# A change to a kernel

A Trainium2 kernel in raw Bass. Each change is traced through the code before it is run; then its result is given, and at the end why.

## The inputs

From the reference program:

~~~python
kernel_name = 'mk_audio_tower_d2_tok_audfeat256_r4_0c0dd4'
~~~

The reference program's inputs, by name, type and shape:

~~~text
x: float32 [64, 375, 16]
L0_tok_W: float32 [64, 256]
L0_tok_b: float32 [64]
L0_tok_gamma: float32 [64]
L0_tok_beta: float32 [64]
L0_attn_Wq: float32 [64, 64]
L0_attn_Wk: float32 [32, 64]
L0_attn_Wv: float32 [32, 64]
L0_attn_Wo: float32 [64, 64]
L0_ffn_gate_w: float32 [64, 8]
L0_ffn_gate_b: float32 [8]
L0_ffn_W1: float32 [8, 64, 128]
L0_ffn_b1: float32 [8, 128]
L0_ffn_W2: float32 [8, 128, 64]
L0_ffn_b2: float32 [8, 64]
L1_attn_x_mix: float32 [6, 64]
L1_attn_W_r: float32 [64, 64]
L1_attn_W_k: float32 [64, 64]
L1_attn_W_v: float32 [64, 64]
L1_attn_W_o: float32 [64, 64]
L1_attn_A_w: float32 [64, 64]
L1_attn_B_w: float32 [64, 64]
L1_attn_b_w: float32 [64]
L1_attn_A_a: float32 [64, 64]
L1_attn_B_a: float32 [64, 64]
L1_attn_b_a: float32 [64]
L1_attn_A_g: float32 [64, 128]
L1_attn_B_g: float32 [128, 64]
L1_attn_k_k: float32 [64]
L1_attn_k_a: float32 [64]
L1_attn_r_k: float32 [64]
L1_attn_gn_w: float32 [64]
L1_attn_gn_b: float32 [64]
L1_ffn_route_id: int32 [64]
L1_ffn_Wi: float32 [128, 64]
L1_ffn_bi: float32 [128]
L1_ffn_Wr: float32 [2, 16, 128, 128]
L1_ffn_br: float32 [2, 16, 128]
L1_ffn_Ws: float32 [2, 1, 128, 128]
L1_ffn_bs: float32 [2, 1, 128]
L1_ffn_Wo: float32 [64, 128]
L1_ffn_bo: float32 [64]
~~~

## The kernel

This version passes the check below. Parts that the changes do not touch are left out, as marked.

~~~python
import numpy as np
import concourse.bass as bass
from concourse import mybir
from contextlib import ExitStack
B, S_IN, F_IN = 64, 375, 16
PATCH, STRIDE, D = 16, 8, 64
T = (S_IN - PATCH) // STRIDE + 1
NH, NKV, HD = 8, 4, 8
E, HID = 8, 128
NR = 16
NL = 2
C = 4
PP = B // 2 // C
W = PP * T
LEVELS = (2, 4, 8, 16)
DECAY = -0.6065306597126334
SS_SCALE = 2.0 ** 20
NEG = -1.0e30
GROUPS = [
    [("tokA", 64), ("tokB", 64), ("mean", 128), ("vecs", 32)],
    [("wq", 128), ("wqr", 128), ("wk", 128), ("wkr", 128), ("wv", NKV * HD), ("cosq", T), ("sinq", T),
     ("cosk", T), ("sink", T), ("headmask", NH), ("identf", 128), ("identd", T), ("wo", 128)],
    [("gw", E), ("gb", E), ("tri", E * E), ("b1", E), ("w1", E * HID), ("w2", E * D), ("b2", 128)],
    [("Wr", 128), ("Wk", 128), ("Wvf", 128), ("Wvt", 64), ("Aw", 128), ("Bw", 128), ("Aa", 128), ("Ba", 128),
     ("Ag", 128), ("Bg", 64), ("Wo", 128), ("reset", W), ("mask4", 4 * T), ("maskL", T), ("negm1", T),
     ("negm1T", T), ("eye2", 2 * T), ("levels", len(LEVELS) * T), ("row32", 1)],
    [("Wi", 128), ("Ws", NL * 128), ("WoT", 64), ("Rb", NL * 128)],
]
COL, GROUP_OF, N_CONST = {}, {}, 0
GROUP_RANGE = []
# ... lines 31 to 37 left out
VECS = ["tok_b", "gamma", "beta", "b_w", "b_a", "k_k", "k_a", "r_k", "gn_w", "gn_b", "bi", "bo",
        "eps_ln", "eps_gn", "zero", "ten_ln2", "mix0", "mix1", "mix2", "mix3", "mix4", "mix5", "eidx", "shared",
        "cw_mid", "cw_low", "rb_mid", "rb_low"]
ARENA = 25 * W
H_, N_ = 0, W
def slot(i):
    return i * W
QBD_, KX_, VD_ = 5 * W, 8 * W, 16 * W
PB_ = VD_ + PP * 2 * NKV * 18
PT_ = PB_ + 512
XT_ = PT_ + 512
CH = T // 1 + 1
M4_, L_, TT_, X_, VT_, KR_ = slot(11), slot(9), slot(3), slot(10), slot(17), slot(1)
U_, Y_ = slot(1), slot(5)
WG1_ = slot(19)
CW_ = slot(13) + 160
SEMS = """rb_steps r_steps g_steps cst0 cst1 cst2 cst3 cst4 cst_bf ids psum0 init oneka rb_split
# ... lines 55 to 61 left out
kk bt0 bt tk kp kt kr1 krr bon0 bon_mm bon vt_mm vt
m_mm m_ev l_ev lv1 tt1 x_mm x_ev t_mm t_ev u_mm u_ev y_mm2 y_ev z_mm z_ev w_mm sa o_mm o_ev
gn_a gn_b2 gn_g ro_mm h3 f_mm f_relu r_mm r_relu fo_mm fo out_done""".split()
LNS = ["lt", "l1", "l2", "l3", "gn", "l4"]
SEMS += [f"x{c}" for c in range(C)] + [f"wg{l}_{c}" for l in range(NL) for c in range(C)]
def norm_steps(k):
    return [("mean", k, 0.6), ("var", k, 0.6)]
STEPS = [("tok", 0, 1.3)] + norm_steps(0) + norm_steps(1) + [("q", 0, 1.2), ("k", 0, 1.2), ("v", 0, 1.6)]
# ... lines 70 to 74 left out
STEPS += norm_steps(3) + [("rk", 0, 1.2), ("vw", 0, 1.2), ("aw", 0, 1.2), ("ab", 0, 0.6), ("gh", 0, 1.2), ("gg", 0, 0.6),
                          ("kk", 0, 0.6), ("vt", 0, 1.2), ("bon", 0, 0.6), ("m", 0, 2.5), ("m", 1, 2.5)]
# ... lines 77 to 80 left out
def schedule():
    keyed, at = [], 0.0
    for n, (name, i, us) in enumerate(STEPS):
        for c in range(C):
            keyed.append((at + SKEW[c], n, c, name, i))
        at += us
    return [(name, i, c) for _, _, c, name, i in sorted(keyed)]
SKEW = (0.0, 0.0, 0.0, 0.0)
ORDER = schedule()
COUNT = {}
for _name, _i, _c in ORDER:
    COUNT[_name, _i, _c] = 1 + sum(1 for key in COUNT if key[0] == _name)
def audio_tower(nc, xT, consts, masks_bf, route, wr, out):
    fp32, bf16, i32 = mybir.dt.float32, mybir.dt.bfloat16, mybir.dt.int32
    ALU, ACT, AX = mybir.AluOpType, mybir.ActivationFunctionType, mybir.AxisListType
    ctx = ExitStack()
    with ctx:
        def sb(name, shape, dt):
            return ctx.enter_context(nc.sbuf_tensor(name, shape, dt))
        sem = {n: ctx.enter_context(nc.semaphore(n)) for n in SEMS}
        K = sb("K", [128, N_CONST], fp32)
        KB = sb("KB", [128, 128 + T + E * 128], bf16)
# ... lines 103 to 105 left out
        rtmp = sb("rtmp", [1, 4, B], fp32)
# ... lines 107 to 113 left out
        WsI = sb("WsI", [128, NL * 128], fp32)
        PS = ctx.enter_context(nc.psum_tensor("PS", [128, 2 * C, 512], fp32))
        def k(name, lo=0, hi=None, p0=0, p1=128):
            o, w = COL[name]
            return K[p0:p1, o + lo:o + (w if hi is None else hi)]
        def vec(name):
            o = COL["vecs"][0] + VECS.index(name)
            return K[:, o:o + 1]
        def a(c, off, n=W, p0=0, p1=128):
            return arena[p0:p1, c, off:off + n]
        def pair(ap, t=T):
            return ap.rearrange("q (p t) -> q p t", t=t)
        def bank(c, b, n=W, lo=0, p0=0, p1=128):
            return PS[p0:p1, 2 * c + b, lo:lo + n]
        def both(c, n=W):
            return PS[:, 2 * c:2 * c + 2, 0:n]
        def over_pairs(ap, n=PP):
            return ap.unsqueeze(1).broadcast_to([ap.shape[0], n, ap.shape[1]])
        def half(c, off, j, lo, n, rows=T):
            return arena[64 * j:64 * j + rows, c, off + lo:off + lo + n]
        def halves(ap):
            return ap.rearrange("q (b w) -> q b w", b=2)
        def to_bank(c, b, n, j, i, rows):
            return PS[64 * j:64 * j + rows, 2 * c + b, n * i:n * i + n]
        def part_bf(c, i):
            return a(c, slot(i), W // 2).bitcast(bf16)
        identb, maskb, selb = KB[:, 0:128], KB[:, 128:128 + T], KB[:, 128 + T:]
        LN_EXP = "natural_log_exp_and_others"
        NORM_SLOTS = {p: (slot(2), slot(3)) for p in LNS}
        NORM_SLOTS["gn"] = (slot(10), slot(17))
        MW = 2 * T
        block = ctx.enter_context(nc.Block())
        @block.sync
        def _(sp):
            def load_consts(g):
                lo, hi = GROUP_RANGE[g]
                sp.dma_start(K[:, lo:hi], consts[:, lo:hi]).then_inc(sem[f"cst{g}"], 16)
            load_consts(0)
            for c in range(C):
                sp.dma_start(a(c, XT_, 2 * PP * CH), xT[:, c, :]).then_inc(sem[f"x{c}"], 16)
                if c == 0:
                    load_consts(1)
                    sp.dma_start(KB[:], masks_bf).then_inc(sem["cst_bf"], 16)
            sp.dma_start(rid[:], route[0:1, :]).then_inc(sem["ids"], 16)
            sp.dma_start(ridb[:], route[0:1, :].broadcast_to([3 * (NR + 1), B])).then_inc(sem["ids"], 16)
            for g in (2, 3, 4):
                load_consts(g)
            sp.wait_ge(sem["r_id"], 1)
            for l in range(NL):
                for c in range(C):
                    if l == 1:
                        sp.wait_ge(sem["h1"], c + 1)
                    for j in range(2):
                        for i in range(PP):
                            b = 32 * j + PP * c + i
                            e = sp.value_load(ride[0:1, b:b + 1], min_val=0, max_val=NR)
                            n = PP * j + i
                            dst = WG0[:, 2 * PP * c + n, :] if l == 0 else a(c, WG1_ + 128 * n, 128)
                            sp.dma_start(dst, wr[:, bass.ds(e * 128 + l * (NR + 1) * 128, 128)]).then_inc(
                                sem[f"wg{l}_{c}"], 16)
            for c in range(C):
                sp.wait_ge(sem["fo"], c + 1)
                sp.dma_start(out[:, c * W:(c + 1) * W], a(c, slot(6))).then_inc(sem["out_done"], 16)
            sp.wait_ge(sem["out_done"], 16 * C)
        @block.gpsimd
        def _(pool):
            g = nc.gpsimd
            for c in range(C):
                g.memset(a(c, QBD_, 3 * W), 0.0)
                g.memset(a(c, VD_, PP * 2 * NKV * 18 + 512), 0.0).then_inc(sem["init"], 1)
            pool.wait_ge(sem["cst4"], 16)
            pool.wait_ge(sem["cst1"], 16)
            for l in range(NL):
                g.tensor_tensor(WsI[:, 128 * l:128 * l + 128], k("Ws", 128 * l, 128 * l + 128), k("identf"),
                                ALU.add).then_inc(sem["wsI"], 1)
            for name, i, c in ORDER:
                n = COUNT[name, i, c]
                if name == "q":
                    pool.wait_ge(sem["q_mul"], n)
                    g.tensor_tensor(a(c, slot(2)), a(c, slot(2)), a(c, slot(3)), ALU.add).then_inc(sem["q_sum"], 1)
                elif name == "k":
                    pool.wait_ge(sem["k_mul"], n)
                    g.tensor_tensor(a(c, slot(4)), a(c, slot(4)), a(c, PT_), ALU.add).then_inc(sem["k_sum"], 1)
                    pool.wait_ge(sem["k_sum"], n)
                    g.tensor_tensor(
                        a(c, KX_, NH * W).rearrange("q (p h t) -> q p h t", h=NH, t=T),
                        pair(a(c, slot(4))).unsqueeze(2).broadcast_to([128, PP, NH, T]),
                        k("headmask").unsqueeze(1).unsqueeze(3).broadcast_to([128, PP, NH, T]),
                        ALU.mult).then_inc(sem["kx"], 1)
                elif name == "y":
                    pool.wait_ge(sem["y_mul"], n)
                    if i:
                        pool.wait_ge(sem["acc"], COUNT["y", i - 1, c])
                    g.tensor_tensor(a(c, H_), a(c, H_), a(c, slot(3 + i % 2)), ALU.add).then_inc(sem["acc"], 1)
                elif name == "kk":
                    pool.wait_ge(sem["kk"], n)
                    g.tensor_tensor(a(c, slot(5)), a(c, slot(3)), a(c, slot(15)), ALU.mult).then_inc(sem["bt0"], 1)
                    pool.wait_ge(sem["bt0"], n)
                    g.tensor_tensor(a(c, slot(5)), a(c, slot(5)), a(c, slot(14)), ALU.mult).then_inc(sem["bt"], 1)
                    pool.wait_ge(sem["kp"], n)
                    g.tensor_tensor(a(c, slot(7)), a(c, slot(10)), a(c, slot(14)), ALU.mult).then_inc(sem["kt"], 1)
                    kr = a(c, KR_, 2 * W).rearrange("q (p u t) -> q p u t", u=2, t=T)
                    g.tensor_tensor(kr[:, :, 1, :], pair(a(c, slot(9))), pair(a(c, slot(13))),
                                    ALU.mult).then_inc(sem["krr"], 1)
                elif name == "m" and i == 1:
                    pool.wait_ge(sem["l_ev"], n)
                    pool.wait_ge(sem["m_ev"], n)
                    tt = a(c, TT_, 2 * W).rearrange("q (p u t) -> q p u t", u=2, t=T)
                    m4 = a(c, M4_, 4 * W).rearrange("q (p u t) -> q p u t", u=4, t=T)
                    g.tensor_tensor(tt[:, :, 0, :], pair(a(c, L_)), over_pairs(k("negm1")), ALU.mult)
                    g.tensor_tensor(tt[:, :, 1, :], m4[:, :, 2, :], over_pairs(k("negm1T")),
                                    ALU.mult).then_inc(sem["lv1"], 1)
                    pool.wait_ge(sem["lv1"], c + 1)
                    tt2 = a(c, TT_, 2 * W).rearrange("q (p t) -> q p t", t=2 * T)
                    g.tensor_tensor(tt2, tt2, over_pairs(k("eye2")), ALU.add).then_inc(sem["tt1"], 1)
                elif name == "var" and LNS[i] == "gn":
                    pool.wait_ge(sem["gn_a"], c + 1)
                    g.tensor_tensor(a(c, slot(10)), a(c, slot(10)), a(c, slot(8)), ALU.add).then_inc(sem["gn_b2"], 1)
                    pool.wait_ge(sem["gn_b2"], c + 1)
                    g.tensor_tensor(a(c, slot(10)), a(c, slot(10)), a(c, slot(16)), ALU.mult).then_inc(sem["gn_g"], 1)
        @block.scalar
        def _(act):
            s = nc.scalar
            loaded = [None]
            def tables(name):
                if loaded[0] != name:
                    s.preload_act_table_set(name)
                    loaded[0] = name
            tables(LN_EXP)
            act.wait_ge(sem["cst0"], 16)
            for name, i, c in ORDER:
# ... lines 245 to 322 left out
                    s.copy(a(c, slot(16)), bank(c, 0)).then_inc(sem["gg"], 1)
                elif name == "kk":
# ... lines 325 to 331 left out
                    s.activation(a(c, slot(4)), a(c, slot(4)), ACT.Exp, scale=-0.5,
                                 bias=vec("ten_ln2")).then_inc(sem["kk_rs"], 1)
                elif name == "vt":
                    act.wait_ge(sem["vt_mm"], n)
                    s.copy(a(c, VT_, 512), bank(c, 0, 512)).then_inc(sem["vt"], 1)
                elif name == "u":
                    act.wait_ge(sem["u_mm"], n)
                    s.copy(a(c, U_, 512), bank(c, 0, 512)).then_inc(sem["u_ev"], 1)
                elif name == "y2":
                    act.wait_ge(sem["y_mm2"], n)
                    s.copy(a(c, Y_, 512), bank(c, 1, 512)).then_inc(sem["y_ev"], 1)
                elif name == "z":
                    act.wait_ge(sem["z_mm"], n)
                    s.activation(a(c, U_, 512), bank(c, 0, 512), ACT.Copy, scale=k("row32")).then_inc(sem["z_ev"], 1)
                elif name == "o":
                    act.wait_ge(sem["o_mm"], n)
                    s.copy(a(c, slot(9)), bank(c, 0)).then_inc(sem["o_ev"], 1)
                elif name == "f":
                    act.wait_ge(sem["f_mm"], n)
# ... lines 351 to 356 left out
        def _(dve):
# ... lines 358 to 382 left out
                v.scalar_tensor_tensor(out=rb, in0=hi, scalar=vec("rb_mid")[0:rows, :], in1=rb, op0=ALU.mult,
                                       op1=ALU.add).then_inc(sem["rb_steps"], 1)
# ... lines 385 to 387 left out
                v.scalar_tensor_tensor(out=out_, in0=hi, scalar=vec("rb_low")[0:rows, :], in1=rb, op0=ALU.mult,
                                       op1=ALU.add).then_inc(sem["rb_split"], 1)
            small = PP * E
            for name, i, c in ORDER:
# ... lines 392 to 508 left out
                    v.scalar_tensor_tensor(out=a(c, slot(5)), in0=part_bf(c, 10), scalar=vec("cw_mid"), in1=bank(c, 1),
                                           op0=ALU.mult, op1=ALU.add).then_inc(sem["c_r"], 1)
                    dve.wait_ge(sem["c_mid"], n)
                    v.scalar_tensor_tensor(out=part_bf(c, 12), in0=part_bf(c, 11), scalar=vec("cw_low"),
                                           in1=a(c, slot(5)), op0=ALU.mult, op1=ALU.add).then_inc(sem["cwT"], 1)
# ... lines 514 to 533 left out
                elif name == "kk":
# ... lines 535 to 539 left out
                                    ALU.add).then_inc(sem["tk"], 1)
                    dve.wait_ge(sem["tk"], n)
                    v.tensor_tensor(a(c, slot(10)), a(c, slot(10)), a(c, slot(12)), ALU.mult).then_inc(sem["kp"], 1)
                    dve.wait_ge(sem["kp"], n)
                    v.scalar_tensor_tensor(out=a(c, slot(8)), in0=a(c, slot(9)), scalar=vec("r_k"), in1=a(c, slot(10)),
                                           op0=ALU.mult, op1=ALU.mult).then_inc(sem["bon0"], 1)
                    dve.wait_ge(sem["kk_rs"], n)
                    v.tensor_tensor(a(c, slot(3)), a(c, slot(3)), a(c, slot(4)), ALU.mult).then_inc(sem["kk"], 1)
                    kr = a(c, KR_, 2 * W).rearrange("q (p u t) -> q p u t", u=2, t=T)
                    dve.wait_ge(sem["kk"], n)
                    v.tensor_tensor(kr[:, :, 0, 1:T], pair(a(c, slot(3)))[:, :, 1:T],
                                    pair(a(c, slot(13)))[:, :, 0:T - 1], ALU.mult)
                    v.tensor_copy(kr[:, :, 0, 0:1], pair(a(c, slot(3)))[:, :, 0:1]).then_inc(sem["kr1"], 1)
                elif name == "bon":
                    dve.wait_ge(sem["bon_mm"], n)
                    v.scalar_tensor_tensor(out=a(c, slot(8)), in0=bank(c, 1), scalar=float(D), in1=a(c, slot(11)),
                                           op0=ALU.mult, op1=ALU.mult).then_inc(sem["bon"], 1)
                elif name == "m":
                    dve.wait_ge(sem["m_mm"], n)
# ... lines 559 to 561 left out
                    v.tensor_tensor(m4, src[:, :, :, 0:4 * T],
                                    k("mask4").unsqueeze(1).unsqueeze(1).broadcast_to([128, 2, 2, 4 * T]),
                                    ALU.mult).then_inc(sem["m_ev"], 1)
                    v.tensor_tensor(lm, src[:, :, :, 4 * T:5 * T],
                                    k("maskL").unsqueeze(1).unsqueeze(1).broadcast_to([128, 2, 2, T]),
                                    ALU.mult).then_inc(sem["l_ev"], 1)
                elif name == "lx":
                    dve.wait_ge(sem["x_mm"], n)
                    v.tensor_tensor(pair(a(c, X_)), pair(bank(c, 0)), over_pairs(k("levels", i * T, i * T + T)),
                                    ALU.mult).then_inc(sem["x_ev"], 1)
                elif name == "lt":
                    dve.wait_ge(sem["t_mm"], n)
                    if i < len(LEVELS) - 1:
                        tt = halves(a(c, TT_, 2 * W))
                        v.tensor_tensor(tt, tt, both(c), ALU.subtract).then_inc(sem["t_ev"], 1)
                    else:
                        tt = a(c, TT_, 2 * W).rearrange("q (p u t) -> q p u t", u=2, t=T)[:, :, 1, :]
                        v.tensor_tensor(tt, tt, pair(bank(c, 1)), ALU.subtract).then_inc(sem["t_ev"], 1)
                elif name == "w":
                    dve.wait_ge(sem["w_mm"], n)
                    v.tensor_tensor(a(c, Y_, 512), a(c, Y_, 512), bank(c, 1, 512), ALU.subtract).then_inc(sem["sa"], 1)
                elif name == "ro":
                    dve.wait_ge(sem["ro_mm"], n)
                    v.tensor_tensor(a(c, H_), a(c, H_), bank(c, 0), ALU.add).then_inc(sem["h3"], 1)
                elif name == "fo":
                    dve.wait_ge(sem["fo_mm"], n)
# ... lines 588 to 590 left out
        def _(pe):
            def mm(o, l, r, start=True, stop=True):
                return nc.tensor.matmul(o, l, r, start=start, stop=stop)
            def m4(c, i, j, u, rows=T):
                return half(c, M4_, j, (4 * i + u) * T, T, rows)
            def tt(c, i, j, u):
                return half(c, TT_, j, (2 * i + u) * T, T)
# ... lines 598 to 600 left out
            for name, i, c in ORDER:
# ... lines 602 to 614 left out
                    mm(bank(c, 0), k("mean"), a(c, src)).then_inc(sem["ln_mean"], 1)
                elif name == "var":
                    pe.wait_ge(sem["ln_sq"], COUNT["mean", i, c])
                    mm(bank(c, 1), k("mean"), a(c, NORM_SLOTS[LNS[i]][1])).then_inc(sem["ln_var"], 1)
# ... lines 619 to 650 left out
                        last = nc.tensor.transpose(bank(c, 1, 128, 128 * g), a(c, PB_ + 128 * g, 128), k("identf"))
# ... lines 652 to 727 left out
                elif name == "kk":
                    pe.wait_ge(sem["kk_sq"], n)
                    mm(bank(c, 1), k("mean"), a(c, slot(4))).then_inc(sem["kk_mm"], 1)
                elif name == "vt":
                    pe.wait_ge(sem["gg"], n)
                    for p, j in pairs:
                        last = mm(to_bank(c, 0, D, j, p, T), half(c, slot(6), j, p * T, T, 64),
                                  k("Wvt", 0, D, 64 * j, 64 * j + 64))
                    last.then_inc(sem["vt_mm"], 1)
                elif name == "bon":
                    pe.wait_ge(sem["bon0"], n)
                    pe.wait_ge(sem["kk_cl"], n)
                    mm(bank(c, 1), k("mean"), a(c, slot(8))).then_inc(sem["bon_mm"], 1)
                elif name == "m":
                    if i == 0:
                        for ready in ("bt", "kt", "krr", "kr1", "bon", "vt"):
                            pe.wait_ge(sem[ready], c + 1)
                    else:
                        pe.wait_ge(sem["l_ev"], COUNT["m", 0, c])
                        pe.wait_ge(sem["m_ev"], COUNT["m", 0, c])
                    for q in range(PP // 2):
                        p = i * PP // 2 + q
                        for u in range(3):
                            for j in range(2):
                                lhs, rhs = [(7, KR_), (5, KR_), (None, slot(5))][u]
                                l = half(c, KR_, j, 2 * p * T, T, 64) if lhs is None else half(c, slot(lhs), j, p * T, T, 64)
                                w = MW if rhs == KR_ else T
                                col = (q % 2) * 5 * T + 2 * T * u
                                r = half(c, rhs, j, (2 if rhs == KR_ else 1) * p * T, w, 64)
                                last = mm(PS[64 * j:64 * j + T, 2 * c + q // 2, col:col + w], l, r)
                    last.then_inc(sem["m_mm"], 1)
                elif name == "lx":
                    if i == 0:
                        pe.wait_ge(sem["tt1"], c + 1)
                    else:
                        pe.wait_ge(sem["t_ev"], COUNT["lt", i - 1, c])
                    for p, j in pairs:
                        last = mm(to_bank(c, 0, T, j, p, T), m4(c, p, j, 2), tt(c, p, j, 0))
                    last.then_inc(sem["x_mm"], 1)
                elif name == "lt":
                    pe.wait_ge(sem["x_ev"], n)
                    for p in range(PP):
                        if i < len(LEVELS) - 1:
                            for j in range(2):
                                last = mm(PS[64 * j:64 * j + T, 2 * c + p // 4, (p % 4) * 2 * T:(p % 4) * 2 * T + T],
                                          tt(c, p, j, 1), half(c, X_, j, p * T, T))
                            for j in range(2):
                                last = mm(PS[64 * j:64 * j + T, 2 * c + p // 4, (p % 4) * 2 * T + T:(p % 4) * 2 * T + 2 * T],
                                          half(c, X_, j, p * T, T), tt(c, p, j, 1))
                        else:
                            for j in range(2):
                                last = mm(to_bank(c, 1, T, j, p, T), half(c, X_, j, p * T, T), tt(c, p, j, 1))
                    last.then_inc(sem["t_mm"], 1)
                elif name == "u":
                    pe.wait_ge(sem["t_ev"], COUNT["lt", len(LEVELS) - 1, c])
                    for p, j in pairs:
                        last = mm(to_bank(c, 0, D, j, p, T), m4(c, p, j, 0), half(c, VT_, j, p * D, D))
                    last.then_inc(sem["u_mm"], 1)
                elif name == "y2":
                    pe.wait_ge(sem["u_ev"], n)
                    for p, j in pairs:
                        last = mm(to_bank(c, 1, D, j, p, T), tt(c, p, j, 1), half(c, U_, j, p * D, D))
                    last.then_inc(sem["y_mm2"], 1)
                elif name == "z":
                    pe.wait_ge(sem["y_ev"], n)
                    for p, j in pairs:
                        last = mm(to_bank(c, 0, D, j, p, T), m4(c, p, j, 2, 32), half(c, Y_, j, p * D, D, 32))
                    last.then_inc(sem["z_mm"], 1)
                elif name == "w":
                    pe.wait_ge(sem["z_ev"], n)
                    for p, j in pairs:
                        last = mm(to_bank(c, 1, D, j, p, T), tt(c, p, j, 1), half(c, U_, j, p * D, D))
                    last.then_inc(sem["w_mm"], 1)
                elif name == "o":
                    pe.wait_ge(sem["sa"], n)
                    for p in range(PP):
                        for u in range(2):
                            for j in range(2):
                                last = mm(bank(c, 0, T, p * T, 64 * j, 64 * j + 64),
                                          half(c, (Y_, VT_)[u], j, p * D, D), m4(c, p, j, (3, 1)[u]), start=(u == 0),
                                          stop=(u == 1))
                    last.then_inc(sem["o_mm"], 1)
# ... lines 810 to 817 left out
                        pe.wait_ge(sem["wsI"], NL)
# ... lines 819 to 822 left out
                elif name == "r":
# ... lines 824 to 829 left out
                    for j in range(2):
# ... lines 831 to 837 left out
                        last = mm(bank(c, j), WsI[:, 128 * i:128 * i + 128], a(c, src + j * W), start=False)
# ... lines 839 to 844 left out
def shape_constants():
# ... lines 846 to 850 left out
    cos = np.tile(np.cos(emb).T, (2 * NH, 1)).astype(np.float32)
    sin = np.tile(np.sin(emb).T, (2 * NH, 1)).astype(np.float32)
    sign = np.tile(np.where(np.arange(HD) < HD // 2, -1.0, 1.0), 2 * NH)[:, None].astype(np.float32)
# ... lines 854 to 862 left out
    z["tri"] = np.tile((np.arange(E)[None, :] < np.arange(E)[:, None]).reshape(1, -1), (128, 1))
    z["reset"] = np.tile((np.arange(W) % T != 0)[None, :], (128, 1))
    z["mask4"] = np.concatenate([r < t, r <= t, r < t, -1.0 * (r <= t)], 1)
    z["maskL"] = r > t
# ... lines 867 to 869 left out
    z["levels"] = np.concatenate([(r // (2 * b) == t // (2 * b)) & (r // b > t // b) for b in LEVELS], 1)
# ... lines 871 to 879 left out
def kernel(**inputs):
# ... lines 881 to 886 left out
    def bd(m):
        o = np.zeros((128, 2 * m.shape[1]), np.float32)
        o[:64, :m.shape[1]] = m
        o[64:, m.shape[1]:] = m
        return o
    def dup(m):
        return np.concatenate([m, m], 0)
# ... lines 894 to 897 left out
    cst.update(
        tokA=wt[:, :128].T, tokB=wt[:, 128:].T, wq=bd(wq.T), wqr=bd(wq[rot].T), wk=bd(wk.T), wkr=bd(wk[rot].T),
        wv=dup(inp["L0_attn_Wv"].T), wo=bd(inp["L0_attn_Wo"].T), gw=dup(inp["L0_ffn_gate_w"]),
        gb=np.tile(inp["L0_ffn_gate_b"][None], (128, 1)), b1=inp["L0_ffn_b1"].T,
# ... lines 902 to 917 left out
    vecs = np.zeros((128, 32), np.float32)
# ... lines 919 to 936 left out
    cst["vecs"] = vecs
# ... lines 938 to 949 left out
    args = [nc.dram_tensor(n, v.shape, _mybir.dt.from_np(v.dtype), kind="ExternalInput").ap() for n, v in arrays.items()]
    args.append(nc.dram_tensor("out", (128, C * W), _mybir.dt.float32, kind="ExternalOutput").ap())
# ... lines 952 to 956 left out
~~~

## The check

Each version is built for the chip and then run in the instruction-level simulator with its race detector on. The run must end, and the outputs must be finite and agree with the reference within bounds. A version can fail by a data race, a semaphore race, a deadlock, NaN or inf, wrong values, a read of memory that it has not written, or a refusal by the build. The simulator fills memory that was never written with NaN and refuses most reads of bytes that still belong to an earlier tile.

## Change 1, to the kernel above

~~~diff
--- before.py
+++ after.py
@@ -17,13 +17,13 @@
 SS_SCALE = 2.0 ** 20
 NEG = -1.0e30
 GROUPS = [
-    [("tokA", 64), ("tokB", 64), ("mean", 128), ("vecs", 32)],
+    [("tokA", 64), ("tokB", 64), ("mean", 128), ("vecs", 36)],
     [("wq", 128), ("wqr", 128), ("wk", 128), ("wkr", 128), ("wv", NKV * HD), ("cosq", T), ("sinq", T),
      ("cosk", T), ("sink", T), ("headmask", NH), ("identf", 128), ("identd", T), ("wo", 128)],
     [("gw", E), ("gb", E), ("tri", E * E), ("b1", E), ("w1", E * HID), ("w2", E * D), ("b2", 128)],
     [("Wr", 128), ("Wk", 128), ("Wvf", 128), ("Wvt", 64), ("Aw", 128), ("Bw", 128), ("Aa", 128), ("Ba", 128),
      ("Ag", 128), ("Bg", 64), ("Wo", 128), ("reset", W), ("mask4", 4 * T), ("maskL", T), ("negm1", T),
-     ("negm1T", T), ("eye2", 2 * T), ("levels", len(LEVELS) * T), ("row32", 1)],
+     ("negm1T", T), ("eye2", 2 * T), ("levels", len(LEVELS) * 2 * T), ("row32", 1)],
     [("Wi", 128), ("Ws", NL * 128), ("WoT", 64), ("Rb", NL * 128)],
 ]
 COL, GROUP_OF, N_CONST = {}, {}, 0
@@ -37,8 +37,7 @@
     GROUP_RANGE.append((_start, N_CONST))
 VECS = ["tok_b", "gamma", "beta", "b_w", "b_a", "k_k", "k_a", "r_k", "gn_w", "gn_b", "bi", "bo",
         "eps_ln", "eps_gn", "zero", "ten_ln2", "mix0", "mix1", "mix2", "mix3", "mix4", "mix5", "eidx", "shared",
-        "cw_mid", "cw_low", "rb_mid", "rb_low"]
-ARENA = 25 * W
+        "cw_mid", "cw_low", "rb_mid", "rb_low", "feat0", "feat1", "tok0", "tok1", "early0", "early1"]
 H_, N_ = 0, W
 def slot(i):
     return i * W
@@ -47,9 +46,11 @@
 PT_ = PB_ + 512
 XT_ = PT_ + 512
 CH = T // 1 + 1
-M4_, L_, TT_, X_, VT_, KR_ = slot(11), slot(9), slot(3), slot(10), slot(17), slot(1)
-U_, Y_ = slot(1), slot(5)
-WG1_ = slot(19)
+M4_, L_, TT_, U_, Y_ = slot(11), slot(9), slot(3), slot(19), slot(3)
+KR_, X_, VT_, LT_, TB_, SA_ = ((slot(1), slot(17)), (slot(5), slot(7)), (slot(1), slot(17)), (slot(10), slot(15)),
+                               (slot(5), slot(7)), (slot(5), slot(19)))
+WG1_ = slot(19) + PP * D
+ARENA = WG1_ + 2 * PP * 128
 CW_ = slot(13) + 160
 SEMS = """rb_steps r_steps g_steps cst0 cst1 cst2 cst3 cst4 cst_bf ids psum0 init oneka rb_split
 r_id r_oh wsI
@@ -59,8 +60,8 @@
 gate_mm g_sub g_exp g_cmp cw cwT_mm c_hi c_r c_mid cwT b2_mm b2_add
 hid_mm gelu y_mm cwb y_mul acc
 delta xi rk_mm rk vw_mm vw aw_mm aw_aa aw_sg ab_mm ab g_hid g_sig gg_mm gg cs ep em kk0 kk_sq kk_mm kk_cl kk_ln kk_rs
-kk bt0 bt tk kp kt kr1 krr bon0 bon_mm bon vt_mm vt
-m_mm m_ev l_ev lv1 tt1 x_mm x_ev t_mm t_ev u_mm u_ev y_mm2 y_ev z_mm z_ev w_mm sa o_mm o_ev
+kk bt0 bt tk kp kt kr1 krr krb bon0 bon_mm bon vt_mm vt
+m_mm m_ev lv1 tt1 ltb ttb lt32 sab x_mm x_ev t_mm t_ev u_mm u_ev y_mm2 y_ev z_mm z_ev w_mm sa o_mm o_ev
 gn_a gn_b2 gn_g ro_mm h3 f_mm f_relu r_mm r_relu fo_mm fo out_done""".split()
 LNS = ["lt", "l1", "l2", "l3", "gn", "l4"]
 SEMS += [f"x{c}" for c in range(C)] + [f"wg{l}_{c}" for l in range(NL) for c in range(C)]
@@ -73,7 +74,8 @@
 for _i in range(E):
     STEPS += [("hid", _i, 1.2), ("y", _i, 0.8)]
 STEPS += norm_steps(3) + [("rk", 0, 1.2), ("vw", 0, 1.2), ("aw", 0, 1.2), ("ab", 0, 0.6), ("gh", 0, 1.2), ("gg", 0, 0.6),
-                          ("kk", 0, 0.6), ("vt", 0, 1.2), ("bon", 0, 0.6), ("m", 0, 2.5), ("m", 1, 2.5)]
+                          ("kk", 0, 0.6), ("bon", 0, 0.6), ("m", 0, 2.5), ("m", 1, 2.5),
+                          ("vt", 0, 1.2)]
 for _i in range(len(LEVELS)):
     STEPS += [("lx", _i, 1.3), ("lt", _i, 2.4)]
 STEPS += [("u", 0, 1.8), ("y2", 0, 1.8), ("z", 0, 1.8), ("w", 0, 1.8), ("o", 0, 2.6)] + norm_steps(4)
@@ -103,7 +105,6 @@
         arena = sb("arena", [128, C, ARENA], fp32)
         WG0 = sb("WG0", [128, B, 128], fp32)
         rid = sb("rid", [1, B], i32)
-        rtmp = sb("rtmp", [1, 4, B], fp32)
         ride = sb("ride", [1, B], i32)
         ridb = sb("ridb", [3 * (NR + 1), B], i32)
         oneh = sb("oneh", [3 * (NR + 1), B], bf16)
@@ -111,7 +112,6 @@
         smax = sb("smax", [128, C, NH], fp32)
         orec = sb("orec", [128, C, 2 * NH], fp32)
         oneka = sb("oneka", [128, 1], fp32)
-        WsI = sb("WsI", [128, NL * 128], fp32)
         PS = ctx.enter_context(nc.psum_tensor("PS", [128, 2 * C, 512], fp32))
         def k(name, lo=0, hi=None, p0=0, p1=128):
             o, w = COL[name]
@@ -135,13 +135,15 @@
             return ap.rearrange("q (b w) -> q b w", b=2)
         def to_bank(c, b, n, j, i, rows):
             return PS[64 * j:64 * j + rows, 2 * c + b, n * i:n * i + n]
+        def m2(c):
+            return a(c, M4_, 4 * W).rearrange("q (p u t) -> q p u t", u=4, t=T)[:, :, 2, :]
         def part_bf(c, i):
             return a(c, slot(i), W // 2).bitcast(bf16)
+        rtmp = a(0, ARENA - 4 * B, 4 * B, 0, 1).rearrange("q (r b) -> q r b", b=B)
         identb, maskb, selb = KB[:, 0:128], KB[:, 128:128 + T], KB[:, 128 + T:]
         LN_EXP = "natural_log_exp_and_others"
         NORM_SLOTS = {p: (slot(2), slot(3)) for p in LNS}
         NORM_SLOTS["gn"] = (slot(10), slot(17))
-        MW = 2 * T
         block = ctx.enter_context(nc.Block())
         @block.sync
         def _(sp):
@@ -184,8 +186,8 @@
             pool.wait_ge(sem["cst4"], 16)
             pool.wait_ge(sem["cst1"], 16)
             for l in range(NL):
-                g.tensor_tensor(WsI[:, 128 * l:128 * l + 128], k("Ws", 128 * l, 128 * l + 128), k("identf"),
-                                ALU.add).then_inc(sem["wsI"], 1)
+                ws = k("Ws", 128 * l, 128 * l + 128)
+                g.tensor_tensor(ws, ws, k("identf"), ALU.add).then_inc(sem["wsI"], 1)
             for name, i, c in ORDER:
                 n = COUNT[name, i, c]
                 if name == "q":
@@ -212,20 +214,18 @@
                     g.tensor_tensor(a(c, slot(5)), a(c, slot(5)), a(c, slot(14)), ALU.mult).then_inc(sem["bt"], 1)
                     pool.wait_ge(sem["kp"], n)
                     g.tensor_tensor(a(c, slot(7)), a(c, slot(10)), a(c, slot(14)), ALU.mult).then_inc(sem["kt"], 1)
-                    kr = a(c, KR_, 2 * W).rearrange("q (p u t) -> q p u t", u=2, t=T)
-                    g.tensor_tensor(kr[:, :, 1, :], pair(a(c, slot(9))), pair(a(c, slot(13))),
-                                    ALU.mult).then_inc(sem["krr"], 1)
-                elif name == "m" and i == 1:
-                    pool.wait_ge(sem["l_ev"], n)
+                    g.tensor_tensor(a(c, slot(12)), a(c, slot(9)), a(c, slot(13)), ALU.mult).then_inc(sem["krr"], 1)
+                elif name == "m":
                     pool.wait_ge(sem["m_ev"], n)
-                    tt = a(c, TT_, 2 * W).rearrange("q (p u t) -> q p u t", u=2, t=T)
-                    m4 = a(c, M4_, 4 * W).rearrange("q (p u t) -> q p u t", u=4, t=T)
-                    g.tensor_tensor(tt[:, :, 0, :], pair(a(c, L_)), over_pairs(k("negm1")), ALU.mult)
-                    g.tensor_tensor(tt[:, :, 1, :], m4[:, :, 2, :], over_pairs(k("negm1T")),
+                    p0, p1 = i * PP // 2, (i + 1) * PP // 2
+                    tt = a(c, TT_, 2 * W).rearrange("q (p u t) -> q p u t", u=2, t=T)[:, p0:p1]
+                    m4 = a(c, M4_, 4 * W).rearrange("q (p u t) -> q p u t", u=4, t=T)[:, p0:p1]
+                    g.tensor_tensor(tt[:, :, 0, :], pair(a(c, L_))[:, p0:p1], over_pairs(k("negm1"), PP // 2), ALU.mult)
+                    g.tensor_tensor(tt[:, :, 1, :], m4[:, :, 2, :], over_pairs(k("negm1T"), PP // 2),
                                     ALU.mult).then_inc(sem["lv1"], 1)
-                    pool.wait_ge(sem["lv1"], c + 1)
-                    tt2 = a(c, TT_, 2 * W).rearrange("q (p t) -> q p t", t=2 * T)
-                    g.tensor_tensor(tt2, tt2, over_pairs(k("eye2")), ALU.add).then_inc(sem["tt1"], 1)
+                    pool.wait_ge(sem["lv1"], n)
+                    tt2 = a(c, TT_ + 2 * p0 * T, W).rearrange("q (p t) -> q p t", t=2 * T)
+                    g.tensor_tensor(tt2, tt2, over_pairs(k("eye2"), PP // 2), ALU.add).then_inc(sem["tt1"], 1)
                 elif name == "var" and LNS[i] == "gn":
                     pool.wait_ge(sem["gn_a"], c + 1)
                     g.tensor_tensor(a(c, slot(10)), a(c, slot(10)), a(c, slot(8)), ALU.add).then_inc(sem["gn_b2"], 1)
@@ -331,18 +331,45 @@
                     act.wait_ge(sem["kk_ln"], n)
                     s.activation(a(c, slot(4)), a(c, slot(4)), ACT.Exp, scale=-0.5,
                                  bias=vec("ten_ln2")).then_inc(sem["kk_rs"], 1)
+                elif name == "bon":
+                    act.wait_ge(sem["krr"], n)
+                    for j in range(2):
+                        kr = a(c, KR_[j], 2 * W).rearrange("q (p u t) -> q p u t", u=2, t=T)
+                        last = s.activation(kr[:, :, 1, :], pair(a(c, slot(12))), ACT.Copy, scale=vec(f"feat{j}"))
+                    last.then_inc(sem["krb"], 1)
+                elif name == "m":
+                    act.wait_ge(sem["m_ev"], n)
+                    p0, p1 = i * PP // 2, (i + 1) * PP // 2
+                    for j in range(2):
+                        last = s.activation(pair(a(c, LT_[j]))[:, p0:p1], m2(c)[:, p0:p1], ACT.Copy, scale=vec(f"tok{j}"))
+                    last.then_inc(sem["ltb"], 1)
                 elif name == "vt":
                     act.wait_ge(sem["vt_mm"], n)
-                    s.copy(a(c, VT_, 512), bank(c, 0, 512)).then_inc(sem["vt"], 1)
+                    for j in range(2):
+                        last = s.activation(a(c, VT_[j], 512), bank(c, 0, 512), ACT.Copy, scale=vec(f"tok{j}"))
+                    last.then_inc(sem["vt"], 1)
+                elif name == "lt" and i == len(LEVELS) - 1:
+                    act.wait_ge(sem["t_ev"], n)
+                    for j in range(2):
+                        last = s.activation(pair(a(c, TB_[j])), a(c, TT_, 2 * W).rearrange(
+                            "q (p u t) -> q p u t", u=2, t=T)[:, :, 1, :], ACT.Copy, scale=vec(f"tok{j}"))
+                    last.then_inc(sem["ttb"], 1)
+                    for j in range(2):
+                        last = s.activation(pair(a(c, LT_[j])), m2(c), ACT.Copy, scale=vec(f"early{j}"))
+                    last.then_inc(sem["lt32"], 1)
                 elif name == "u":
                     act.wait_ge(sem["u_mm"], n)
                     s.copy(a(c, U_, 512), bank(c, 0, 512)).then_inc(sem["u_ev"], 1)
                 elif name == "y2":
+                    act.wait_ge(sem["ttb"], n)
                     act.wait_ge(sem["y_mm2"], n)
                     s.copy(a(c, Y_, 512), bank(c, 1, 512)).then_inc(sem["y_ev"], 1)
                 elif name == "z":
                     act.wait_ge(sem["z_mm"], n)
                     s.activation(a(c, U_, 512), bank(c, 0, 512), ACT.Copy, scale=k("row32")).then_inc(sem["z_ev"], 1)
+                elif name == "w":
+                    act.wait_ge(sem["sa"], 2 * n - 1)
+                    s.activation(a(c, SA_[0], 512), a(c, Y_, 512), ACT.Copy, scale=vec("tok0")).then_inc(sem["sab"], 1)
                 elif name == "o":
                     act.wait_ge(sem["o_mm"], n)
                     s.copy(a(c, slot(9)), bank(c, 0)).then_inc(sem["o_ev"], 1)
@@ -545,11 +572,15 @@
                                            op0=ALU.mult, op1=ALU.mult).then_inc(sem["bon0"], 1)
                     dve.wait_ge(sem["kk_rs"], n)
                     v.tensor_tensor(a(c, slot(3)), a(c, slot(3)), a(c, slot(4)), ALU.mult).then_inc(sem["kk"], 1)
-                    kr = a(c, KR_, 2 * W).rearrange("q (p u t) -> q p u t", u=2, t=T)
                     dve.wait_ge(sem["kk"], n)
-                    v.tensor_tensor(kr[:, :, 0, 1:T], pair(a(c, slot(3)))[:, :, 1:T],
-                                    pair(a(c, slot(13)))[:, :, 0:T - 1], ALU.mult)
-                    v.tensor_copy(kr[:, :, 0, 0:1], pair(a(c, slot(3)))[:, :, 0:1]).then_inc(sem["kr1"], 1)
+                    for j in range(2):
+                        kr = a(c, KR_[j], 2 * W).rearrange("q (p u t) -> q p u t", u=2, t=T)
+                        v.scalar_tensor_tensor(out=kr[:, :, 0, 1:T], in0=pair(a(c, slot(3)))[:, :, 1:T],
+                                               scalar=vec(f"feat{j}"), in1=pair(a(c, slot(13)))[:, :, 0:T - 1],
+                                               op0=ALU.mult, op1=ALU.mult)
+                        last = v.tensor_scalar(kr[:, :, 0, 0:1], pair(a(c, slot(3)))[:, :, 0:1], vec(f"feat{j}"), None,
+                                               ALU.mult)
+                    last.then_inc(sem["kr1"], 1)
                 elif name == "bon":
                     dve.wait_ge(sem["bon_mm"], n)
                     v.scalar_tensor_tensor(out=a(c, slot(8)), in0=bank(c, 1), scalar=float(D), in1=a(c, slot(11)),
@@ -561,14 +592,17 @@
                     lm = a(c, L_ + i * (W // 2), W // 2).rearrange("q (b i u) -> q b i u", b=2, u=T)
                     v.tensor_tensor(m4, src[:, :, :, 0:4 * T],
                                     k("mask4").unsqueeze(1).unsqueeze(1).broadcast_to([128, 2, 2, 4 * T]),
-                                    ALU.mult).then_inc(sem["m_ev"], 1)
+                                    ALU.mult)
                     v.tensor_tensor(lm, src[:, :, :, 4 * T:5 * T],
                                     k("maskL").unsqueeze(1).unsqueeze(1).broadcast_to([128, 2, 2, T]),
-                                    ALU.mult).then_inc(sem["l_ev"], 1)
+                                    ALU.mult).then_inc(sem["m_ev"], 1)
                 elif name == "lx":
                     dve.wait_ge(sem["x_mm"], n)
-                    v.tensor_tensor(pair(a(c, X_)), pair(bank(c, 0)), over_pairs(k("levels", i * T, i * T + T)),
-                                    ALU.mult).then_inc(sem["x_ev"], 1)
+                    x = a(c, X_[0], 2 * (X_[1] - X_[0])).rearrange("q (j w) -> q j w", j=2)[:, :, 0:W]
+                    level = k("levels", 2 * i * T, 2 * (i + 1) * T).rearrange("q (j t) -> q j t", j=2)
+                    v.tensor_tensor(x.rearrange("q j (p t) -> q j p t", t=T),
+                                    pair(bank(c, 0)).unsqueeze(1).broadcast_to([128, 2, PP, T]),
+                                    level.unsqueeze(2).broadcast_to([128, 2, PP, T]), ALU.mult).then_inc(sem["x_ev"], 1)
                 elif name == "lt":
                     dve.wait_ge(sem["t_mm"], n)
                     if i < len(LEVELS) - 1:
@@ -580,6 +614,8 @@
                 elif name == "w":
                     dve.wait_ge(sem["w_mm"], n)
                     v.tensor_tensor(a(c, Y_, 512), a(c, Y_, 512), bank(c, 1, 512), ALU.subtract).then_inc(sem["sa"], 1)
+                    dve.wait_ge(sem["sa"], 2 * n - 1)
+                    v.tensor_scalar(a(c, SA_[1], 512), a(c, Y_, 512), vec("tok1"), None, ALU.mult).then_inc(sem["sa"], 1)
                 elif name == "ro":
                     dve.wait_ge(sem["ro_mm"], n)
                     v.tensor_tensor(a(c, H_), a(c, H_), bank(c, 0), ALU.add).then_inc(sem["h3"], 1)
@@ -591,10 +627,10 @@
         def _(pe):
             def mm(o, l, r, start=True, stop=True):
                 return nc.tensor.matmul(o, l, r, start=start, stop=stop)
-            def m4(c, i, j, u, rows=T):
-                return half(c, M4_, j, (4 * i + u) * T, T, rows)
-            def tt(c, i, j, u):
-                return half(c, TT_, j, (2 * i + u) * T, T)
+            def m4(c, p, u):
+                return a(c, M4_ + (4 * p + u) * T, T)
+            def tt(c, p, u):
+                return a(c, TT_ + (2 * p + u) * T, T)
             pairs = [(i, j) for i in range(PP) for j in range(2)]
             pe.wait_ge(sem["psum0"], 1)
             pe.wait_ge(sem["cst0"], 16)
@@ -728,83 +764,87 @@
                 elif name == "kk":
                     pe.wait_ge(sem["kk_sq"], n)
                     mm(bank(c, 1), k("mean"), a(c, slot(4))).then_inc(sem["kk_mm"], 1)
-                elif name == "vt":
-                    pe.wait_ge(sem["gg"], n)
-                    for p, j in pairs:
-                        last = mm(to_bank(c, 0, D, j, p, T), half(c, slot(6), j, p * T, T, 64),
-                                  k("Wvt", 0, D, 64 * j, 64 * j + 64))
-                    last.then_inc(sem["vt_mm"], 1)
                 elif name == "bon":
                     pe.wait_ge(sem["bon0"], n)
                     pe.wait_ge(sem["kk_cl"], n)
                     mm(bank(c, 1), k("mean"), a(c, slot(8))).then_inc(sem["bon_mm"], 1)
                 elif name == "m":
                     if i == 0:
-                        for ready in ("bt", "kt", "krr", "kr1", "bon", "vt"):
-                            pe.wait_ge(sem[ready], c + 1)
+                        for ready in ("bt", "kt", "krb", "kr1", "bon"):
+                            pe.wait_ge(sem[ready], COUNT["kk", 0, c])
                     else:
-                        pe.wait_ge(sem["l_ev"], COUNT["m", 0, c])
                         pe.wait_ge(sem["m_ev"], COUNT["m", 0, c])
                     for q in range(PP // 2):
                         p = i * PP // 2 + q
+                        kt, bt = a(c, slot(7) + p * T, T), a(c, slot(5) + p * T, T)
                         for u in range(3):
                             for j in range(2):
-                                lhs, rhs = [(7, KR_), (5, KR_), (None, slot(5))][u]
-                                l = half(c, KR_, j, 2 * p * T, T, 64) if lhs is None else half(c, slot(lhs), j, p * T, T, 64)
-                                w = MW if rhs == KR_ else T
+                                kr = KR_[j] + 2 * p * T
+                                l, r = [(kt, a(c, kr, 2 * T)), (bt, a(c, kr, 2 * T)), (a(c, kr, T), bt)][u]
                                 col = (q % 2) * 5 * T + 2 * T * u
-                                r = half(c, rhs, j, (2 if rhs == KR_ else 1) * p * T, w, 64)
-                                last = mm(PS[64 * j:64 * j + T, 2 * c + q // 2, col:col + w], l, r)
+                                last = mm(PS[64 * j:64 * j + T, 2 * c + q // 2, col:col + (1 if u == 2 else 2) * T], l, r)
                     last.then_inc(sem["m_mm"], 1)
+                elif name == "vt":
+                    pe.wait_ge(sem["m_ev"], COUNT["m", 1, c])
+                    for p, j in pairs:
+                        last = mm(to_bank(c, 0, D, j, p, T), half(c, slot(6), j, p * T, T, 64),
+                                  k("Wvt", 0, D, 64 * j, 64 * j + 64))
+                    last.then_inc(sem["vt_mm"], 1)
                 elif name == "lx":
                     if i == 0:
-                        pe.wait_ge(sem["tt1"], c + 1)
+                        pe.wait_ge(sem["tt1"], COUNT["m", 1, c])
+                        pe.wait_ge(sem["ltb"], COUNT["m", 1, c])
+                        pe.wait_ge(sem["vt"], COUNT["vt", 0, c])
                     else:
                         pe.wait_ge(sem["t_ev"], COUNT["lt", i - 1, c])
                     for p, j in pairs:
-                        last = mm(to_bank(c, 0, T, j, p, T), m4(c, p, j, 2), tt(c, p, j, 0))
+                        last = mm(to_bank(c, 0, T, j, p, T), a(c, LT_[j] + p * T, T), tt(c, p, 0))
                     last.then_inc(sem["x_mm"], 1)
                 elif name == "lt":
                     pe.wait_ge(sem["x_ev"], n)
                     for p in range(PP):
                         if i < len(LEVELS) - 1:
+                            lo = (p % 4) * 2 * T
                             for j in range(2):
-                                last = mm(PS[64 * j:64 * j + T, 2 * c + p // 4, (p % 4) * 2 * T:(p % 4) * 2 * T + T],
-                                          tt(c, p, j, 1), half(c, X_, j, p * T, T))
+                                last = mm(PS[64 * j:64 * j + T, 2 * c + p // 4, lo:lo + T], tt(c, p, 1),
+                                          a(c, X_[j] + p * T, T))
                             for j in range(2):
-                                last = mm(PS[64 * j:64 * j + T, 2 * c + p // 4, (p % 4) * 2 * T + T:(p % 4) * 2 * T + 2 * T],
-                                          half(c, X_, j, p * T, T), tt(c, p, j, 1))
+                                last = mm(PS[64 * j:64 * j + T, 2 * c + p // 4, lo + T:lo + 2 * T],
+                                          a(c, X_[j] + p * T, T), tt(c, p, 1))
                         else:
                             for j in range(2):
-                                last = mm(to_bank(c, 1, T, j, p, T), half(c, X_, j, p * T, T), tt(c, p, j, 1))
+                                last = mm(to_bank(c, 1, T, j, p, T), a(c, X_[j] + p * T, T), tt(c, p, 1))
                     last.then_inc(sem["t_mm"], 1)
                 elif name == "u":
                     pe.wait_ge(sem["t_ev"], COUNT["lt", len(LEVELS) - 1, c])
                     for p, j in pairs:
-                        last = mm(to_bank(c, 0, D, j, p, T), m4(c, p, j, 0), half(c, VT_, j, p * D, D))
+                        last = mm(to_bank(c, 0, D, j, p, T), m4(c, p, 0), a(c, VT_[j] + p * D, D))
                     last.then_inc(sem["u_mm"], 1)
                 elif name == "y2":
+                    pe.wait_ge(sem["ttb"], n)
                     pe.wait_ge(sem["u_ev"], n)
                     for p, j in pairs:
-                        last = mm(to_bank(c, 1, D, j, p, T), tt(c, p, j, 1), half(c, U_, j, p * D, D))
+                        last = mm(to_bank(c, 1, D, j, p, T), a(c, TB_[j] + p * T, T), a(c, U_ + p * D, D))
                     last.then_inc(sem["y_mm2"], 1)
                 elif name == "z":
+                    pe.wait_ge(sem["lt32"], n)
                     pe.wait_ge(sem["y_ev"], n)
                     for p, j in pairs:
-                        last = mm(to_bank(c, 0, D, j, p, T), m4(c, p, j, 2, 32), half(c, Y_, j, p * D, D, 32))
+                        last = mm(to_bank(c, 0, D, j, p, T), a(c, LT_[j] + p * T, T), a(c, Y_ + p * D, D))
                     last.then_inc(sem["z_mm"], 1)
                 elif name == "w":
                     pe.wait_ge(sem["z_ev"], n)
                     for p, j in pairs:
-                        last = mm(to_bank(c, 1, D, j, p, T), tt(c, p, j, 1), half(c, U_, j, p * D, D))
+                        last = mm(to_bank(c, 1, D, j, p, T), a(c, TB_[j] + p * T, T), a(c, U_ + p * D, D))
                     last.then_inc(sem["w_mm"], 1)
                 elif name == "o":
-                    pe.wait_ge(sem["sa"], n)
+                    pe.wait_ge(sem["sab"], n)
+                    pe.wait_ge(sem["sa"], 2 * n)
                     for p in range(PP):
                         for u in range(2):
                             for j in range(2):
                                 last = mm(bank(c, 0, T, p * T, 64 * j, 64 * j + 64),
-                                          half(c, (Y_, VT_)[u], j, p * D, D), m4(c, p, j, (3, 1)[u]), start=(u == 0),
+                                          a(c, (SA_, VT_)[u][j] + p * D, D), m4(c, p, (3, 1)[u]), start=(u == 0),
                                           stop=(u == 1))
                     last.then_inc(sem["o_mm"], 1)
                 elif name == "ro":
@@ -835,7 +875,7 @@
                             b = PP * j + p
                             w = WG0[:, 2 * PP * c + b, :] if i == 0 else a(c, WG1_ + 128 * b, 128)
                             mm(bank(c, j, T, p * T), w, a(c, src + j * W + p * T, T), start=False, stop=False)
-                        last = mm(bank(c, j), WsI[:, 128 * i:128 * i + 128], a(c, src + j * W), start=False)
+                        last = mm(bank(c, j), k("Ws", 128 * i, 128 * i + 128), a(c, src + j * W), start=False)
                     last.then_inc(sem["r_mm"], 1)
                 elif name == "fo":
                     pe.wait_ge(sem["r_relu"], COUNT["r", 1, c])
@@ -863,11 +903,12 @@
     z["tri"] = np.tile((np.arange(E)[None, :] < np.arange(E)[:, None]).reshape(1, -1), (128, 1))
     z["reset"] = np.tile((np.arange(W) % T != 0)[None, :], (128, 1))
     z["mask4"] = np.concatenate([r < t, r <= t, r < t, -1.0 * (r <= t)], 1)
-    z["maskL"] = r > t
+    z["maskL"] = (r > t) & (r < T)
     z["negm1"] = -1.0 * ((r // 2 == t // 2) & (r > t))
     z["negm1T"] = -1.0 * ((r // 2 == t // 2) & (r < t))
     z["eye2"] = np.concatenate([r == t, r == t], 1)
-    z["levels"] = np.concatenate([(r // (2 * b) == t // (2 * b)) & (r // b > t // b) for b in LEVELS], 1)
+    z["levels"] = np.concatenate([(r // (2 * b) == t // (2 * b)) & (r // b > t // b) & (r < T) & (q[:, None] // 64 == j)
+                                  for b in LEVELS for j in range(2)], 1)
     z["row32"] = r >= 32
     out = {n: np.asarray(x, np.float32) for n, x in z.items()}
     causal = np.where((r < T) & (t > r), NEG, 0.0)
@@ -915,7 +956,7 @@
         rb[at:at + NR] = inp["L1_ffn_br"].transpose(1, 0, 2).reshape(NR, -1)
         rb[at + NR] = inp["L1_ffn_bs"][:, 0].reshape(-1)
     cst["b2"], cst["Rb"] = b2, rb
-    vecs = np.zeros((128, 32), np.float32)
+    vecs = np.zeros((128, 36), np.float32)
     cols = dict(tok_b=inp["L0_tok_b"], gamma=inp["L0_tok_gamma"], beta=inp["L0_tok_beta"], b_w=inp["L1_attn_b_w"],
                 b_a=inp["L1_attn_b_a"], k_k=inp["L1_attn_k_k"], k_a=inp["L1_attn_k_a"], r_k=inp["L1_attn_r_k"],
                 gn_w=inp["L1_attn_gn_w"], gn_b=inp["L1_attn_gn_b"], bo=inp["L1_ffn_bo"])
@@ -934,6 +975,9 @@
     vecs[:, VECS.index("cw_low")] = -1.0 * (row % 64 // E >= 2)
     vecs[:, VECS.index("rb_mid")] = -1.0 * (row // (NR + 1) >= 1)
     vecs[:, VECS.index("rb_low")] = -1.0 * (row // (NR + 1) >= 2)
+    for j in range(2):
+        for n, rows in (("feat", D), ("tok", T), ("early", 32)):
+            vecs[64 * j:64 * j + rows, VECS.index(f"{n}{j}")] = 1
     cst["vecs"] = vecs
     packed = np.zeros((128, N_CONST), np.float32)
     for n, (o, w) in COL.items():
~~~

### Trace

1. Hunks in order.
 - GROUPS: `vecs` 36, `levels` 2x wider. VECS gains `feat`, `tok` and `early`.
 - Layout: `U_` = slot 19, `Y_` = slot 3; pairs for `KR_, X_, VT_, LT_, TB_, SA_`; `WG1_` moves; `ARENA` grows.
 - SEMS: `l_ev` goes; `krb ltb ttb lt32 sab` come. STEPS: `vt` moves behind `m`.
 - `rtmp` aliases the arena; `WsI` is replaced by an in-place `Ws`.
 - Pool: `krr` into slot 12, `m` run per half. ACT: new `bon`, `m`, `lt`, `w`; masked `vt`. DVE: masked `kr`, one `m_ev`, doubled `x`, second `sa`.
 - PE: full 128-row contractions. Constants: `maskL`, `levels`, vecs.

2. Geometry. T=45, W=360, PP=8, D=64. `WG1_` = 6840+512 = 7352 and `ARENA` = 7352+2048 = 9400. `U_` and `SA_[1]` occupy 6840..7352 and end exactly at `WG1_`. VECS now has 34 names in 36 columns.

3. Does it fit?
 - K columns are 292+1033+1752+2406+704 = 6187, or 24748 bytes.
 - KB is 2394, the arena 4*9400*4 = 150400, WG0 32768.
 - The id and statistics tensors printed in the diff (`rid`, `ride`, `ridb`, `oneh`, `smax`, `orec`, `oneka`) add about 1284.
 - Sum: about 211594 of about 212,800 (the Trainium skill's SBUF page gives about 208 KiB usable). One allocation line, between `oneh` and `smax`, is left out; about 1.2 KB remains for it. Without dropping `rtmp` and `WsI` (2048 bytes) the sum would exceed the limit. Not closed completely, but it fits as printed.

4. `rtmp` sits at columns 9144..9400 of chunk 0. Who else writes there? Only WG1 tiles n=14 and 15 of c=0, issued after `sp.wait_ge(sem["r_id"], 1)` and, for l=1, `sp.wait_ge(sem["h1"], c + 1)`. XT ends at 8672. The users of `rtmp` are left out; nothing printed reads it late. `Ws` in place: Pool waits `cst4` and `cst1`, and PE waits `wsI` >= NL.

5. `kr` at kk. Could `KR_[1]` (6120..6840) still be read by an earlier step? DVE writes after `kk_rs`, which ACT issues after its `gg` copy, itself behind PE's `gg_mm`; PE reads through `gg` are finished. Slot 16 ends at 6120.
 - `krr` goes to slot 12 behind `pool.wait_ge(sem["kp"], n)`, so DVE's read of `tk` there is done.
 - ACT `bon` waits `krr` and writes the u=1 columns of both copies; DVE writes u=0. PE `m` waits `krb`, `kr1`, `bt`, `kt` and `bon`, each at c+1. Every byte of KR is written.

6. PE `m`. For p=0, j=1: lhsT `kt` [128,45], rhs KR_[1] [128,90], output partitions 64..108, columns 0..90; u=2 ends at 225, and q=1 ends at 450 of 512. Copy j is zero outside rows 64j..64j+63, so the 128-row sum equals the old 64-row sum. For i=1 PE waits `m_ev` at c+1; `m_ev` now sits on the second DVE read of the banks. The Trainium skill describes VectorE as strict FIFO, so the earlier M4 write is covered.

7. Counts. `m` has n = c+1 for i=0 and 5+c for i=1. `m_ev`, `lv1`, `tt1` and `ltb` each rise once per step, so waits at n and at `COUNT["m", 1, c]` agree. Pool at i=0 writes slot 3 only, at i=1 slot 4; the old slot 3 `kk` was read by Pool's `bt0` and DVE's `kr`, both before `m_mm`.

8. LT_ in slots 10 and 15. M4 covers slots 11 to 14, ending where slot 15 starts. Slot 10 (`kp`) was read by `kt` and `bon0`, slot 15 by `bt0` and `tk`; all precede `m_mm`, and ACT waits `m_ev`. PE `lx` 0 waits `ltb` and `tt1`.

9. `vt` late. It reads slot 6 with bank 0. Is slot 6 intact? KR uses 1,2 and 17,18; TT 3,4; slots 5 and 7 are neighbours. PE waits `m_ev` for i=1, so bank 0 is drained. ACT writes VT over KR_[0] and KR_[1] after `vt_mm`, hence after all `m` reads. `lx` 0 waits `vt` before overwriting bank 0.

10. Stale rows 45..63 now enter sums; does a garbage row leak? `mask4` is zero for r>=45; `maskL` now has `(r < T)`, which matters at r=45, t=44, where `negm1` is -1. TT rows 45..63 do pick up minus stale PSUM in `lt`, but they meet only LT (tok mask) or X, whose `levels` hold `(r < T)` and the j test. VT, TB, SA and LT are masked. U and Y garbage meets TB and LT zeros. The banks held finite data when whole-partition reads occurred in the passing order. The definition of `q` is left out; its use assumes an arange(128).

11. DVE `lx`. x spans slots 5..8 as [128,2,1440/2], cut to 0:W, so slots 5 and 7; slot 8 (bonus) is untouched. Operands are [128,2,8,45], three free dims, one PSUM input. `levels` columns 2iT..2(i+1)T: the last trip is 270..360 of 360. Bt and kt in those slots were consumed at `m_mm`.

12. Last `lt`. ACT waits `t_ev` at 13+c; X was read before `t_mm`, so TB may replace it. The `early` LT replaces the one last read in `lx` 3. PE `y2` waits `ttb`, `z` waits `lt32`. Y_ in slot 3 destroys TT: ACT itself waits `ttb`, and PE uses only TB afterwards. The 32-row mask reproduces the old 32-row `z`.

13. `w` and `o`. DVE `sa` for c: 2c+1, then 2c+2; ACT waits 2n-1, PE 2n, one incrementer. SA_[1] replaces U after `w_mm`. SA_[0] covers 1800..2312, running into slot 6, dead since `vt`; TB_[0] was read by `w`. Bank 0 was drained at `z_ev`. In `o`, j=0 and j=1 groups lie in different quadrants, start before stop for each p.

14. Deadlock? Pool, ACT, DVE and PE follow the same step order; ACT `bon` needs Pool `kk`, which needs DVE `kk` and ACT's earlier `kk`. No backward wait appears. K=128 with outputs at partition 64 is a legal column tile by the tensor-engine page. Later writers of slots 10 and 17 (gn) follow `o_mm`.

15. Weighing: no printed fault. The riskiest access is Y_ over TT, closed by `act.wait_ge(sem["ttb"], n)`; next is KR_[1] in slots 17 and 18, closed through `kk_rs`. Residual doubt is the tight SBUF total and the unprinted `rtmp` users. The forecast is a pass.

Verdict before the run: it passes the check (chance of passing: 83 in 100).

### Result

The version passed the check.

## Why change 1 passed

A near version failed with a semaphore race:

~~~text
SemaphoreRace: PE (I-6391) waits for semaphore $213 sab >= 2, which can be met by DVE (I-3693) (incremented it to 1), Activation (I-2810) (incremented it to 2) and also by DVE (I-3693) (incremented it to 1), Activation (I-2810) (incremented it to 2), Activation (I-2812) (incremented it to 4): on hardware the wait may pass after either.
~~~

From that version to this one:

~~~diff
--- before.py
+++ after.py
@@ -369,5 +369,5 @@
                     s.activation(a(c, U_, 512), bank(c, 0, 512), ACT.Copy, scale=k("row32")).then_inc(sem["z_ev"], 1)
                 elif name == "w":
-                    act.wait_ge(sem["sa"], n)
+                    act.wait_ge(sem["sa"], 2 * n - 1)
                     s.activation(a(c, SA_[0], 512), a(c, Y_, 512), ACT.Copy, scale=vec("tok0")).then_inc(sem["sab"], 1)
                 elif name == "o":
@@ -615,6 +615,6 @@
                     dve.wait_ge(sem["w_mm"], n)
                     v.tensor_tensor(a(c, Y_, 512), a(c, Y_, 512), bank(c, 1, 512), ALU.subtract).then_inc(sem["sa"], 1)
-                    dve.wait_ge(sem["sa"], n)
-                    v.tensor_scalar(a(c, SA_[1], 512), a(c, Y_, 512), vec("tok1"), None, ALU.mult).then_inc(sem["sab"], 1)
+                    dve.wait_ge(sem["sa"], 2 * n - 1)
+                    v.tensor_scalar(a(c, SA_[1], 512), a(c, Y_, 512), vec("tok1"), None, ALU.mult).then_inc(sem["sa"], 1)
                 elif name == "ro":
                     dve.wait_ge(sem["ro_mm"], n)
@@ -839,5 +839,6 @@
                     last.then_inc(sem["w_mm"], 1)
                 elif name == "o":
-                    pe.wait_ge(sem["sab"], 2 * n)
+                    pe.wait_ge(sem["sab"], n)
+                    pe.wait_ge(sem["sa"], 2 * n)
                     for p in range(PP):
                         for u in range(2):
~~~

The most exposed place is the handoff of the two masked copies of `Y_` from `w` to `o`. ACT writes `SA_[0]` and DVE writes `SA_[1]`, and PE needs both.

In the near version both writers incremented `sab`, and PE waited for the sum, `2 * n`. The message shows the fault for the wait at 2: one DVE and one ACT increment give 2, but `Activation (I-2812)`, a further ACT increment, is also among those that can meet the wait. In that version neither writer waits for the other's masked copy of the same chunk: ACT's wait on `sa` counts only the subtractions, and in `w` DVE waits on nothing that ACT raises there, so the total of 2 on `sab` does not show that ACT has finished its copy. That the further increment belongs to the next chunk is likely; the message does not name the chunk.

In this version each semaphore has one writer. ACT alone raises `sab`, and PE waits `pe.wait_ge(sem["sab"], n)`. DVE alone raises `sa`, twice per chunk: the subtraction takes it to 2n-1 and the masked copy to 2n. ACT and DVE wait `2 * n - 1`, PE waits `2 * n`. Each value is then reached by one increment in DVE's own order.

The deciding rule, that where each increment is 1 an increment which a wait does not count must be ordered after the wait or after the increments that it counts, is the one behind the message.

On a chip. No chip run of this version is shown, and a pass in the simulator leaves that open.

The trace in hindsight. The forecast was right. Step 13 decided it: with c from 0, `sa` goes to 2c+1 and 2c+2, which are 2n-1 and 2n, and it names one incrementer; it did the same for neither `sab` nor the reason a shared count would fail, though ACT is its sole writer in the code.

Step 7's counts hold: 1 to 4 for i=0, 5 to 8 for i=1.



The result settles, for the simulator, the doubts on space in step 3 and on `rtmp` in step 4, both resting on left-out lines; step 10 also assumed the definition of `q`.

To carry over. When a change splits one buffer into copies written by two engines, check that the consumer waits on a separate count for each writer, or that every increment a shared wait does not count is ordered after the wait or after the increments that it counts, and recompute every wait on a semaphore that now rises twice per chunk.
